# A change to a kernel

A Trainium2 kernel in Tile for eight cores. Each change is traced through the code before it is run; then its result is given, and at the end why.

## The inputs

From the reference program:

~~~python
kernel_name = 'mk_adj_preln_d2_adj_r2_3fe8db'
~~~

The reference program's inputs, by name, type and shape, before any split over the cores:

~~~text
x: bfloat16 [4096, 128]
adj: bfloat16 [4096, 4096]
L0_gnn_W_msg: bfloat16 [128, 128]
L0_gnn_b_msg: bfloat16 [128]
L0_gnn_W_ih: bfloat16 [384, 128]
L0_gnn_W_hh: bfloat16 [384, 128]
L0_gnn_b_ih: bfloat16 [384]
L0_gnn_b_hh: bfloat16 [384]
L1_gnn_beta: bfloat16 [1]
~~~

## The kernel

This version passes the check below.

~~~python
import re
import concourse.tile as tile
from concourse import mybir
BF = mybir.dt.bfloat16
F32 = mybir.dt.float32
ACTF = mybir.ActivationFunctionType
OP = mybir.AluOpType
ENG = mybir.EngineType
GROUPS = [list(range(8))]
CORES = ("core_a", "core_b", "hbm")
NEG = 1e9
N, D, T, R = 4096, 128, 4, 8
PW = 258
SAFE = 40.0
D_UNITS = [(0, 0), (0, 1), (1, 0), (1, 1), (1, 2), (3, 3)]
F_UNITS = [(0, 2), (0, 3), (1, 3), (2, 0), (2, 2), (2, 3), (3, 0), (3, 2)]
E_UNITS = [(t, q) for t in range(T) for q in range(T) if (t, q) not in D_UNITS + F_UNITS]
EF_UNITS = E_UNITS + F_UNITS
ORDER = """
    amax01 tr01@0 tr00@1 tr03@2 amax00 amax02 amax03 h_tr@3 amx0 tr02@4 ev03:ACT dg0:ACT ev02:ACT ev00:DVE xh
    ev01:DVE agg00@5 drow00 agg01 agg02 agg03 tr10@6 w_tr@2 tr11@1 aggc0:ACT h_cp w_cp amax11 ev10:DVE amb0@4 amax10
    agg10@0 msg0 tr13@3 ev11:ACT drow01 ambc0:DVE w_half amax13 relu0:ACT amax12 amx1 tr12@6 ev13:ACT gpre0 gate0
    dsub02:POOL tr20@2 rz0 ev12:ACT agg11 tr21@4 amax21 t1a0 w10:ACT v1a0 t1b0 nn0 ev20:ACT agg12 drow12 agg13
    wn0:POOL aggc1:ACT gpre1 v1b0:DVE amax22 msg1 amax23 dg1:DVE amax31 xn0:POOL ev21:ACT bst0 relu1:ACT tr22@1
    dsub03:POOL ev22:ACT tr23@5 bag0 gate1 amax20 agg20@3 amb1@6 pin00 uu0 sq0:ACT pwa0 agg21 rz1 ev23:ACT amax33
    pin10 agg22 tr32@2 w11:POOL amx2 pwb0 t1a1 agg23 drow11 v1a1 tr30@4 t1b1 n20:ACT nn1 v1b1:DVE tr31@0 ev32:DVE
    ambc1:ACT wn1:DVE amax30 xn1:POOL ntr0@1 aggc2:ACT msg2 gpre2 dg2:ACT bst1 ev30:ACT ncp0:DVE h20:POOL relu2:DVE
    snd0 bag1 tr33@5 gate2 pin01 ev31:ACT uu1 agg30@6 rz2 qcp0:DVE pwa1 ev33:ACT agg31 sq1:DVE pin11 w12:ACT t1a2
    v1a2 t1b2 pwb1 agg32 nn2 n21:ACT amb2@2 amax32 agg33 h21:DVE ntr1@1 wn2:DVE gpre3 amx3 v1b2:POOL xn2:DVE
    aggc3:ACT drow10 dg3:ACT ncp1:DVE bst2 snd1 ambc2:ACT bag2 msg3 pin02 oo0@4 relu3:ACT qcp1:ACT S001@3 uu2 pwa2
    sq2:DVE gate3 rz3 pin12 S000@0 amb3@5 t1a3 X001 oo1@1 S101@2 v1a3 w13:ACT pwb2 t1b3 ambc3:ACT S100@6 nn3 n22:DVE
    X000 ntr2@3 wn3:DVE O001 v1b3:POOL xn3:DVE h22:POOL S010@5 bst3 S110@0 ncp2:ACT qcp2:ACT snd2 bag3 pin03 uu3 X100
    S011@3 sq3:DVE pin13 X010 X101 S210@6 pwb3 dsub32:DVE X011 S111@5 O010 X110 O000 n23:DVE ntr3@2 dsub21:DVE pwa3
    S211@3 ncp3:ACT X210 S020@0 S121@2 S120@6 h23:POOL snd3 dsub13:DVE O011 qcp3:ACT X111 S311@5 drow33 X120
    dsub23:POOL O100 G020 dsub31:DVE X121 S021@6 dsub30:DVE X020 X311 O101 S031@2 G021 S331@0 X021 G031 S130@5 O110
    X211 S131@6 dsub22:POOL O120 X031 G130 S030@3 G131 X130 O020 X131 O111 S321@2 X331 G030 O121 O130 S300@5 dexp21
    O021 G321 G300 X030 S301@6 dsub20:POOL X300 G301 S310@0 O031 O131 S320@3 rc1 O030 S330@5 X301 fo1 S221@1 X310
    S200@6 so1 G320 X320 M210:POOL S230@0 rc0 fo0 X321 X330 G221 G200 O331 M211:POOL S220@4 O300 oo2@3 S201@2 G230
    so0 G220 dexp31 X221 X220 O330 O320 O301 wr1 X230 O321 O210 O211 G201 S231@5 X200 M310:DVE O220 G231 O221 O310
    M311:POOL O311 X201 X231 O230 O200 rc3 fo3 so3 O201 O231 rc2 fo2 so2 wr3
"""
def input_shard_spec():
    return {"x": (CORES, None), "adj": (CORES, None)}
class Plan:
    def __init__(self):
        self.items = {}
    def add(self, name, eng, dur, deps, fn=None, **kw):
        engs = eng if isinstance(eng, dict) else {eng: dur}
        self.items[name] = (next(iter(engs)), fn)
    def pool(self, name, bufs):
        pass
    def run(self):
        entries = [re.fullmatch(r"(\w+?)(?::([A-Z]+))?(?:@(\d))?", entry).groups() for entry in ORDER.split()]
        assert sorted(name for name, _, _ in entries) == sorted(n for n, (_, fn) in self.items.items() if fn)
        for name, eng, bank in entries:
            first, fn = self.items[name]
            self.bank = int(bank or 0)
            fn(eng or first)
def kernel(tc, ins, outs):
    nc = tc.nc
    out = outs[0]
    with (
        tc.sbuf_pool(name="const", bufs=1) as cp,
        tc.sbuf_pool(name="work", bufs=3) as wp,
        tc.sbuf_pool(name="prob", bufs=8) as pp,
        tc.psum_pool(name="pso", bufs=1) as po,
    ):
        hall = cp.tile([128, R, T * D], BF, name="hall")
        pieces = [cp.tile([128, R, PW], BF, name=f"piece{q}") for q in range(T)]
        oalls = [cp.tile([128, R, 2, D], BF, name=f"oall{q}") for q in range(T // 2)]
        banks = [po.tile([128, 512], F32, name=f"bank{k}") for k in range(7)]
        late = cp.tile([128, R, T * D], BF, name="late")
        with (
            tc.collective(replica_groups=GROUPS,
                          shared_outs=[hall[:]] + [p[:] for p in pieces] + [o[:] for o in oalls] + [late[:]],
                          sems=11) as cc,
        ):
          with tc.manual_schedule(engines={ENG.PE, ENG.DVE, ENG.Activation, ENG.Pool, ENG.SP}):
            def send_all(k, dst, src):
                inc = cc.remote_dma_broadcast_einops(dst, src, remote_sem=cc.sems[k], repeat="R p f -> S p R f")
                cc.wait_inc(cc.sems[k], inc, acquire=[dst])
            xt = cp.tile([128, T, D], BF, name="xt")
            nc.sync.dma_start(out=xt[:], in_=ins["x"].rearrange("(p t) d -> p t d", t=T))
            A = cp.tile([128, T, N], BF, name="A")
            adj_v = ins["adj"].rearrange("(p t) j -> t p j", t=T)
            def load_a(t, c):
                return nc.sync.dma_start(out=A[:, t, c * 2048:(c + 1) * 2048],
                                         in_=adj_v[t][:, c * 2048:(c + 1) * 2048])
            load_a(0, 0)
            load_a(0, 1)
            ones = cp.tile([128, 128], BF, name="ones")
            nc.vector.memset(ones[:], 1.0)
            wst = cp.tile([128, 7, 128], BF, name="wst")
            epst = cp.tile([128, 1], F32, name="epst")
            nc.vector.memset(epst[:], 1e-5)
            warm = cp.tile([128, 2], F32, name="warm")
            nc.scalar.activation(warm[:, 0:1], epst[:], ACTF.Sqrt)
            ident = cp.tile([128, 128], BF, name="ident")
            nc.gpsimd.memset(ident[:], 0.0)
            nc.gpsimd.affine_select(out=ident[:], in_=ident[:], compare_op=OP.not_equal, fill=1.0,
                                    base=0, pattern=[[-1, 128]], channel_multiplier=1)
            brow = cp.tile([128, 512], BF, name="brow")
            nc.vector.memset(brow[:], 0.0)
            bmc = cp.tile([128, 1], BF, name="bmc")
            beta = cp.tile([128, 1], BF, name="beta")
            nc.gpsimd.dma_start(out=brow[0:1, 0:384], in_=ins["L0_gnn_b_ih"][:].unsqueeze(0))
            nc.gpsimd.dma_start(out=brow[0:1, 384:512], in_=ins["L0_gnn_b_hh"][256:384].unsqueeze(0))
            nc.gpsimd.dma_start(out=brow[1:2, 0:256], in_=ins["L0_gnn_b_hh"][0:256].unsqueeze(0))
            nc.gpsimd.dma_start(out=bmc[:], in_=ins["L0_gnn_b_msg"][:].unsqueeze(1))
            nc.gpsimd.dma_start(out=beta[:], in_=ins["L1_gnn_beta"][:].unsqueeze(0).to_broadcast([128, 1]))
            mhalf = cp.tile([128, 4], F32, name="mhalf")
            nc.vector.memset(mhalf[:], -0.5)
            send = [cp.tile([128, PW], BF, name=f"send{t}") for t in range(T)]
            for _ in range(9):
                nc.tensor.matmul(banks[5][:], ones[:], ones[:].unsqueeze(1).to_broadcast([128, 4, 128]),
                                 start=True, stop=True)
            st = cp.tile([128, T, 6], F32, name="st")
            mv = cp.tile([128, T, 2], F32, name="mv")
            for t in range(T):
                nc.vector.bn_stats(st[:, t, :], xt[:, t, :])
            for t in range(T):
                nc.vector.bn_aggr(mv[:, t, :], st[:, t, :])
            sd = cp.tile([128, T], F32, name="sd")
            rstd = cp.tile([128, T], F32, name="rstd")
            nc.scalar.activation(sd[:], mv[:, :, 1], ACTF.Sqrt, bias=epst[:])
            xc = cp.tile([128, T, D], BF, name="xc")
            for t in (0, 1, 2):
                nc.vector.tensor_scalar(xc[:, t, :], xt[:, t, :], mv[:, t, 0:1], 0.0, op0=OP.subtract, op1=OP.max)
            nc.vector.reciprocal(rstd[:], sd[:])
            nc.vector.tensor_scalar(xc[:, 3, :], xt[:, 3, :], mv[:, 3, 0:1], 0.0, op0=OP.subtract, op1=OP.max)
            h = cp.tile([128, T, D], BF, name="h")
            nc.scalar.mul(h[:, 0, :], xc[:, 0, :], rstd[:, 0:1])
            nc.vector.tensor_scalar_mul(h[:, 1, :], xc[:, 1, :], rstd[:, 1:2])
            send_all(0, hall[:, :, 0:2 * D], h[:, 0:2, :].rearrange("p t d -> p (t d)"))
            nc.scalar.mul(h[:, 3, :], xc[:, 3, :], rstd[:, 3:4])
            last_h = nc.vector.tensor_scalar_mul(h[:, 2, :], xc[:, 2, :], rstd[:, 2:3])
            nc.scalar.activation(warm[:, 1:2], epst[:], ACTF.Tanh)
            send_all(10, hall[:, :, 2 * D:], h[:, 2:4, :].rearrange("p t d -> p (t d)"))
            for t in range(1, T):
                for c in range(2):
                    if (t, c) == (1, 1):
                        nc.sync.dma_start(out=wst[:, 0, :], in_=ins["L0_gnn_W_msg"][:, :])
                        nc.sync.dma_start(out=wst[:, 1:4, :], in_=ins["L0_gnn_W_ih"].rearrange("(p g) d -> p g d", g=3))
                        nc.sync.dma_start(out=wst[:, 4:7, :], in_=ins["L0_gnn_W_hh"].rearrange("(p g) d -> p g d", g=3))
                    ld = load_a(t, c)
                    tc.add_manual_dep(ld.ins, last_h.ins.name,
                                      mybir.DependencyInfo(mybir.DependencyClass.Sync, mybir.DependencyReason.DATA),
                                      reason="send first")
            for t in range(T):
                nc.gpsimd.memset(send[t][:, 128:130], 1.0)
            xh = cp.tile([128, T, D], F32, name="xh")
            wT = cp.tile([128, 7 * 128], BF, name="wT")
            bmf = cp.tile([128, 1], F32, name="bmf")
            bsc = cp.tile([128, 1], F32, name="bsc")
            sqb = cp.tile([128, 1], F32, name="sqb")
            flag = cp.tile([128, 1], mybir.dt.int32, name="flag")
            hT = cp.tile([128, T, 128], BF, name="hT")
            AT = cp.tile([128, T, T, R, 128], BF, name="AT")
            Av = A[:].rearrange("i t (r p q) -> i t r q p", r=R, q=T)
            x1 = cp.tile([128, T, D], F32, name="x1")
            qT = cp.tile([128, T, 128], BF, name="qT")
            am4 = cp.tile([128, T, 4], F32, name="am4")
            nam = cp.tile([128, T], F32, name="nam")
            Dr = cp.tile([128, len(D_UNITS), R, 128], BF, name="Dr")
            ET = cp.tile([128, len(EF_UNITS), R, 128], BF, name="ET")
            amB = cp.tile([128, T, 128], BF, name="amB")
            ob = cp.tile([128, T, D], BF, name="ob")
            rec = cp.tile([128, T], F32, name="rec")
            Ob = po.tile([128, 512], F32, name="Ob")
            O = [None, None, None, Ob[:, 0:129]]
            V = {}
            P = Plan()
            P.pool("tp", 4)
            P.pool("ch", 2)
            P.pool("P", 8)
            P.pool("EC", 3)
            P.pool("dT", 3)
            mm = lambda *a, **k: nc.tensor.matmul(*a, skip_group_check=True, **k)
            v, s, g_, pe = "DVE", "ACT", "POOL", "PE"
            def bank32():
                return banks[P.bank][:].rearrange("p (k i) -> p k i", k=4)
            def bank16():
                return banks[P.bank][:].bitcast(BF).rearrange("p (k i) -> p k i", k=8)
            def on(eng):
                return {v: nc.vector, g_: nc.gpsimd}[eng]
            def copy(eng, dst, src):
                if eng == v:
                    nc.vector.tensor_copy(dst, src)
                else:
                    nc.scalar.copy(dst, src)
            def w_tr(e):
                V["pw"] = bank16()
                for k in range(7):
                    nc.tensor.transpose(V["pw"][:, k, :], wst[:, k, :], ident[:])
            def w_cp(e):
                pw = V["pw"]
                copy(e, wT[:, 0:128], pw[:, 0, :])
                copy(e, wT[:, 128:512].rearrange("d (p g) -> d g p", g=3), pw[:, 1:4, :])
                copy(e, wT[:, 512:896].rearrange("d (p g) -> d g p", g=3), pw[:, 4:7, :])
            def w_half(e):
                nc.vector.tensor_scalar_mul(wT[:, 768:896], wT[:, 768:896], 0.5)
                nc.vector.tensor_scalar_mul(brow[0:1, 384:512], brow[0:1, 384:512], 0.5)
                nc.vector.tensor_scalar_mul(bsc[:], beta[:], 1.0 / NEG)
                nc.vector.tensor_mul(sqb[:], beta[:], beta[:])
                nc.vector.tensor_scalar(flag[:], sqb[:], SAFE * SAFE, None, op0=OP.is_gt)
                nc.vector.tensor_copy(bmf[:], bmc[:])
            def h_tr(e):
                V["ph"] = bank16()
                for t in range(T):
                    nc.tensor.transpose(V["ph"][:, t, :], h[:, t, :], ident[:])
            P.add("w_tr", pe, 0.46, [], w_tr, take="tp", release=11.1)
            P.add("w_cp", s, 0.9, ["w_tr"], w_cp, free=["w_tr"])
            P.add("w_half", v, 0.6, ["w_cp"], w_half, release=8.5)
            P.add("xh", v, 0.62, [], lambda e: nc.vector.scalar_tensor_tensor(
                xh[:], h[:], 0.5, xt[:], op0=OP.mult, op1=OP.add), release=5.2)
            P.add("h_tr", pe, 0.27, [], h_tr, take="tp", release=5.2)
            P.add("h_cp", v, 0.35, ["h_tr"], lambda e: copy(e, hT[:], V["ph"][:, 0:T, :]), free=["h_tr"])
            P.add("hall", "N0", 0.1, [], release=8.6)
            arrive = {(0, 0): 4.3, (0, 1): 5.6, (1, 0): 10.55, (1, 1): 12.9, (2, 0): 14.5, (2, 1): 16.1,
                      (3, 0): 17.7, (3, 1): 19.25}
            for (t, c), when in arrive.items():
                P.add(f"A{t}{c}", f"N{t}{c}", 0.1, [], release=when)
            def layer0(t):
                def tr(g):
                    def f(e):
                        ps = V["ps", t, g] = bank16()
                        for k in range(8):
                            nc.tensor.transpose(ps[:, k, :], Av[:, t, g * 2 + k % 2, k // 2, :], ident[:])
                    return f
                def ev(g):
                    return lambda e: copy(e, AT[:, t, :, g * 2:g * 2 + 2, :],
                                          V["ps", t, g][:].rearrange("p (q r) i -> p q r i", q=T))
                def agg(g):
                    def f(e):
                        if g == 0:
                            V["ch", t] = banks[P.bank]
                        for k in range(8):
                            q, r = k // 2, g * 2 + k % 2
                            nc.tensor.matmul(V["ch", t][:, 0:128], hall[:, r, q * D:(q + 1) * D], AT[:, t, q, r, :],
                                             start=(g == 0 and k == 0), stop=(g == 3 and k == 7))
                    return f
                for g in range(4):
                    P.add(f"tr{t}{g}", pe, 0.53, [f"A{t}{g // 2}"], tr(g), take="tp")
                    P.add(f"ev{t}{g}", {v: 0.6, s: 0.9}, 0, [f"tr{t}{g}"], ev(g), free=[f"tr{t}{g}"])
                for g in range(4):
                    P.add(f"agg{t}{g}", pe, 0.53, [f"ev{t}{g}", "hall"] + ([f"agg{t}{g - 1}"] if g else []), agg(g),
                          take="tp" if g == 0 else None)
                def w(name, width=128, dt=F32):
                    if (name, t) not in V:
                        V[name, t] = wp.tile([128, width], dt, name=name, bufs=4)
                    return V[name, t]
                def step(name, eng, dur, deps, fn, **kw):
                    P.add(f"{name}{t}", eng, dur, [f"{d}{t}" if f"{d}{t}" in P.items else d for d in deps],
                          fn, **kw)
                def aggc(e):
                    copy(e, w("aggT", 128, BF)[:], V["ch", t][:, 0:128])
                def msg(e):
                    mm(V["ch", t][:, 0:128], wT[:, 0:128], w("aggT")[:], start=True, stop=True)
                def gpre(e):
                    mm(Ob[:], ones[:], brow[:], start=True, stop=False)
                    mm(Ob[:, 0:256], hT[:, t, :], wT[:, 512:768], start=False, stop=False)
                    mm(Ob[:, 384:512], hT[:, t, :], wT[:, 768:896], start=False, stop=True)
                def relu(e):
                    if e == s:
                        nc.scalar.activation(w("msgT", 128, BF)[:], V["ch", t][:, 0:128], ACTF.Relu, bias=bmf[:])
                    else:
                        nc.vector.tensor_scalar(w("msgT", 128, BF)[:], V["ch", t][:, 0:128], bmf[:], 0.0,
                                                op0=OP.add, op1=OP.max)
                def gate(e):
                    mm(Ob[:, 0:384], w("msgT")[:], wT[:, 128:512], start=False, stop=True)
                def rz(e):
                    nc.scalar.activation(w("rz", 256)[:], Ob[:, 0:256], ACTF.Tanh, scale=0.5)
                def t1a(e):
                    nc.vector.scalar_tensor_tensor(w("t1")[:], w("rz")[:, 0:128], 1.0, Ob[:, 384:512],
                                                   op0=OP.add, op1=OP.mult)
                def t1b(e):
                    nc.vector.tensor_add(w("t1")[:], w("t1")[:], Ob[:, 256:384])
                def nn(e):
                    nc.scalar.activation(w("nn")[:], w("t1")[:], ACTF.Tanh)
                def w1(e):
                    if e == s:
                        nc.scalar.activation(w("w1")[:], w("rz")[:, 128:256], ACTF.Copy, bias=0.5, scale=-0.5)
                    else:
                        on(e).tensor_scalar(w("w1")[:], w("rz")[:, 128:256], -0.5, 0.5, op0=OP.mult, op1=OP.add)
                def v1a(e):
                    nc.vector.scalar_tensor_tensor(w("v1")[:], w("rz")[:, 128:256], 0.5, h[:, t, :],
                                                   op0=OP.mult, op1=OP.mult)
                def v1b(e):
                    on(e).tensor_add(w("v1")[:], w("v1")[:], xh[:, t, :])
                def wn(e):
                    on(e).tensor_mul(w("w1")[:], w("w1")[:], w("nn")[:])
                def xn(e):
                    on(e).tensor_add(x1[:, t, :], w("w1")[:], w("v1")[:])
                def bst(e):
                    nc.vector.bn_stats(w("st2", 6)[:], x1[:, t, :])
                def bag(e):
                    nc.vector.bn_aggr(w("mv2", 2)[:], w("st2")[:])
                def uu(e):
                    nc.vector.tensor_scalar(w("u")[:], x1[:, t, :], w("mv2")[:, 0:1], 0.0, op0=OP.subtract, op1=OP.max)
                def pin0(e):
                    nc.vector.tensor_scalar_add(w("pin", 2)[:, 0:1], w("mv2")[:, 1:2], 1e-5)
                def pwa(e):
                    nc.gpsimd.tensor_tensor(w("pout", 1)[:], w("pin")[:, 0:1], mhalf[:, 0:1], op=OP.pow)
                def sq(e):
                    if e == v:
                        nc.vector.scalar_tensor_tensor(w("usq")[:], w("u")[:], 1.0, w("u")[:], op0=OP.mult, op1=OP.mult,
                                                       accum_out=w("su", 1)[:])
                    else:
                        nc.scalar.activation(w("usq")[:], w("u")[:], ACTF.Square, accum_out=w("su", 1)[:])
                def pin1(e):
                    nc.vector.scalar_tensor_tensor(w("pin")[:, 1:2], w("pin")[:, 0:1], 1e-7, w("su")[:],
                                                   op0=OP.mult, op1=OP.add)
                def pwb(e):
                    nc.gpsimd.tensor_tensor(w("poun", 1)[:], w("pin")[:, 1:2], mhalf[:, 0:1], op=OP.pow)
                def n2(e):
                    if e == s:
                        nc.scalar.mul(w("n2", 128, BF)[:], w("u")[:], w("poun")[:])
                    else:
                        nc.vector.tensor_scalar_mul(w("n2", 128, BF)[:], w("u")[:], w("poun")[:])
                def h2(e):
                    if e == v:
                        nc.vector.tensor_scalar_mul(send[t][:, 0:128], w("u")[:], w("pout")[:])
                    elif e == g_:
                        nc.gpsimd.tensor_scalar(send[t][:, 0:128], w("u")[:], w("pout")[:], 0.0, op0=OP.mult, op1=OP.add)
                    else:
                        nc.scalar.mul(send[t][:, 0:128], w("u")[:], w("pout")[:])
                def ntr(e):
                    V["pn", t] = bank16()
                    nc.tensor.transpose(V["pn", t][:, 0, :], w("n2")[:], ident[:])
                def ncp(e):
                    copy(e, send[t][:, 130:258], V["pn", t][:, 0, :])
                def qcp(e):
                    if e == s:
                        nc.scalar.mul(qT[:, t, :], send[t][:, 130:258], bsc[:])
                    else:
                        nc.vector.tensor_scalar_mul(qT[:, t, :], send[t][:, 130:258], bsc[:])
                def snd(e):
                    send_all(1 + t, pieces[t][:], send[t][:])
                C = 2.0
                step("aggc", {s: 0.16, v: 0.2}, 0, [f"agg{t}3"], aggc, bias=C)
                step("msg", pe, 0.07, ["aggc", "w_cp"], msg, bias=C)
                step("gpre", pe, 0.48, ["h_cp", "w_half", f"agg{t}3"] + ([f"t1b{t - 1}"] if t else []), gpre, bias=C)
                step("relu", {v: 0.26, s: 0.25}, 0, ["msg", "w_half"], relu, bias=C, free=[f"agg{t}0"])
                step("gate", pe, 0.2, ["relu", "gpre"], gate, bias=C)
                step("rz", s, 0.26, ["gate"], rz, bias=C)
                step("t1a", v, 0.2, ["rz"], t1a, bias=C)
                step("t1b", v, 0.2, ["t1a"], t1b, bias=C)
                step("nn", s, 0.2, ["t1b"], nn, bias=C)
                step("w1", {v: 0.135, g_: 0.26, s: 0.2}, 0, ["rz"], w1, bias=C)
                step("v1a", v, 0.2, ["rz"], v1a, bias=C)
                step("v1b", {v: 0.2, g_: 0.41}, 0, ["v1a", "xh"], v1b, bias=C)
                step("wn", {v: 0.2, g_: 0.41}, 0, ["w1", "nn"], wn, bias=C)
                step("xn", {v: 0.2, g_: 0.41}, 0, ["wn", "v1b"], xn, bias=C)
                step("bst", v, 0.2, ["xn"], bst, bias=C)
                step("bag", v, 0.08, ["bst"], bag, bias=C)
                step("uu", v, 0.2, ["bag"], uu, bias=C)
                step("pin0", v, 0.07, ["bag"], pin0, bias=C)
                step("pwa", g_, 0.5, ["pin0"], pwa, bias=C)
                step("sq", {v: 0.22, s: 0.3}, 0, ["uu"], sq, bias=C)
                step("pin1", v, 0.07, ["pin0", "sq"], pin1, bias=C)
                step("pwb", g_, 0.5, ["pin1"], pwb, bias=C)
                step("n2", {v: 0.2, s: 0.29}, 0, ["pwb"], n2, bias=C)
                step("h2", {v: 0.2, s: 0.29, g_: 0.34}, 0, ["pwa", "uu"], h2, bias=C)
                step("ntr", pe, 0.07, ["n2"], ntr, take="tp", bias=C)
                step("ncp", {s: 0.16, v: 0.2}, 0, ["ntr"], ncp, free=[f"ntr{t}"], bias=C)
                step("qcp", {v: 0.16, s: 0.29}, 0, ["ncp"], qcp, bias=C)
                step("snd", g_, 0.3, ["h2", "ncp"], snd, bias=C)
                step("xfer", "Q", 1.47, ["snd"], None, release=18.3)
                step("got", f"N{t}", 0.35, ["xfer"], None)
                def amax(c):
                    def f(e):
                        junk = wp.tile([128, 1024], BF, name="junk", bufs=1)
                        nc.vector.tensor_scalar(junk[:], A[:, t, c * 1024:(c + 1) * 1024], -1.0, None,
                                                op0=OP.mult, op1=OP.min, accum_out=am4[:, t, c:c + 1])
                    return f
                def amx(e):
                    nc.vector.tensor_reduce(nam[:, t:t + 1], am4[:, t, :], op=OP.min, axis=mybir.AxisListType.X)
                def dg(e):
                    if e == s:
                        nc.scalar.mul(w("dg", 128, BF)[:], ident[:], nam[:, t:t + 1])
                    else:
                        nc.vector.tensor_scalar_mul(w("dg", 128, BF)[:], ident[:], nam[:, t:t + 1])
                def amb(e):
                    V["pb", t] = banks[P.bank]
                    nc.tensor.matmul(V["pb", t][:, 0:128], ones[:], w("dg")[:], start=True, stop=True)
                def ambc(e):
                    copy(e, amB[:, t, :], V["pb", t][:, 0:128])
                for c in range(4):
                    P.add(f"amax{t}{c}", v, 0.6, [f"A{t}{c // 2}"], amax(c))
                step("amx", v, 0.1, [f"amax{t}{c}" for c in range(4)], amx)
                step("dg", {v: 0.16, s: 0.29}, 0, ["amx"], dg)
                step("amb", pe, 0.07, ["dg"], amb, take="tp")
                step("ambc", {s: 0.16, v: 0.2}, 0, ["amb"], ambc, free=[f"amb{t}"])
            for t in range(T):
                layer0(t)
            cnt = [0] * T
            def unit(t, q):
                is_d, is_f = (t, q) in D_UNITS, (t, q) in F_UNITS
                def drow(e):
                    nc.gpsimd.tensor_scalar(Dr[:, D_UNITS.index((t, q)), :, :], Av[:, t, :, q, :], 1.0, nam[:, t:t + 1],
                                            op0=OP.mult, op1=OP.add)
                def dsub(e):
                    if is_f:
                        dst = ET[:, EF_UNITS.index((t, q)), :, :]
                    else:
                        V["dT", t, q] = wp.tile([128, R, 128], BF, name="dT", bufs=4)
                        dst = V["dT", t, q][:]
                    on(e).tensor_add(dst, AT[:, t, q, :, :],
                                         amB[:, t, :].unsqueeze(1).to_broadcast([128, R, 128]))
                def dexp(e):
                    nc.scalar.activation(ET[:, EF_UNITS.index((t, q)), :, :], V["dT", t, q][:], ACTF.Exp, scale=NEG)
                def smm(half):
                    def f(e):
                        S = V["S", t, q, half] = bank32()
                        for k in range(4):
                            r = half * 4 + k
                            nc.tensor.matmul(S[:, k, :], pieces[q][:, r, 130:258], qT[:, t, :],
                                             start=True, stop=not is_d)
                            if is_d:
                                nc.tensor.matmul(S[:, k, :], Dr[:, D_UNITS.index((t, q)), r, :], ident[:],
                                                 start=False, stop=True)
                    return f
                def ex(half):
                    def f(e):
                        S = V["S", t, q, half]
                        if is_f:
                            V["P", t, q, half] = pp.tile([128, 4, 128], BF, name="P")
                            nc.scalar.activation(V["P", t, q, half][:], S[:], ACTF.Exp, scale=NEG)
                        elif is_d:
                            V["P", t, q, half] = pp.tile([128, 4, 128], BF, name="P")
                            nc.scalar.activation(V["P", t, q, half][:], S[:], ACTF.Exp, scale=NEG)
                        else:
                            V["EC", t, q, half] = wp.tile([128, 4, 128], BF, name="EC", bufs=6)
                            nc.scalar.activation(V["EC", t, q, half][:], S[:], ACTF.Exp, scale=NEG)
                    return f
                def fadd(half):
                    def f(e):
                        nc.vector.tensor_add(V["S", t, q, half][:], V["S", t, q, half][:],
                                             ET[:, EF_UNITS.index((t, q)), half * 4:half * 4 + 4, :])
                    return f
                def pm(half):
                    def f(e):
                        V["P", t, q, half] = pp.tile([128, 4, 128], BF, name="P")
                        on(e).tensor_mul(V["P", t, q, half][:], V["EC", t, q, half][:],
                                             ET[:, EF_UNITS.index((t, q)), half * 4:half * 4 + 4, :])
                    return f
                def omm(half):
                    def f(e):
                        for k in range(4):
                            mm(O[t], V["P", t, q, half][:, k, :], pieces[q][:, half * 4 + k, 0:129],
                               start=(cnt[t] == 0), stop=(cnt[t] == 31))
                            cnt[t] += 1
                    return f
                u = f"{t}{q}"
                B = (T - t) * 0.6 + (T - q) * 0.1
                if is_d:
                    P.add(f"drow{u}", g_, 1.1, [f"amx{t}"], drow)
                elif is_f:
                    P.add(f"dsub{u}", {v: 0.6, g_: 2.07}, 0, [f"ambc{t}"] + [f"ev{t}{g}" for g in range(4)], dsub)
                else:
                    P.add(f"dsub{u}", {v: 0.6, g_: 2.07}, 0, [f"ambc{t}"] + [f"ev{t}{g}" for g in range(4)], dsub, take="dT")
                    P.add(f"dexp{u}", s, 0.95, [f"dsub{u}"], dexp, free=[f"dsub{u}"])
                for half in range(2):
                    x = f"{u}{half}"
                    P.add(f"S{x}", pe, 0.53 if is_d else 0.265, [f"qcp{t}", f"got{q}"] + ([f"drow{u}"] if is_d else []),
                          smm(half), take="tp", bias=B)
                    if is_f:
                        P.add(f"G{x}", v, 0.62, [f"S{x}", f"dsub{u}"], fadd(half), free=[f"S{x}"])
                        P.add(f"X{x}", s, 0.5, [f"G{x}"], ex(half), take="P")
                        P.add(f"O{x}", pe, 0.27, [f"X{x}", "t1b3" if t == 3 else f"oo{t}"], omm(half), free=[f"X{x}"])
                    elif is_d:
                        P.add(f"X{x}", s, 0.48, [f"S{x}"], ex(half), take="P", free=[f"S{x}"], bias=B)
                        P.add(f"O{x}", pe, 0.27, [f"X{x}", "t1b3" if t == 3 else f"oo{t}"], omm(half),
                              free=[f"X{x}"], bias=B)
                    else:
                        P.add(f"X{x}", s, 0.48, [f"S{x}"], ex(half), take="EC", free=[f"S{x}"], bias=B)
                        P.add(f"M{x}", {v: 0.34, g_: 1.11}, 0, [f"X{x}", f"dexp{u}"], pm(half), take="P", free=[f"X{x}"], bias=B)
                        P.add(f"O{x}", pe, 0.27, [f"M{x}", "t1b3" if t == 3 else f"oo{t}"], omm(half),
                              free=[f"M{x}"], bias=B)
            for t in range(T):
                for q in range(T):
                    unit(t, q)
            def fin(t):
                def oo(e):
                    O[t] = banks[P.bank][:, 0:129]
                def rc(e):
                    nc.vector.reciprocal(rec[:, t:t + 1], O[t][:, 128:129])
                def fo(e):
                    nc.vector.scalar_tensor_tensor(ob[:, t, :], O[t][:, 0:128], rec[:, t:t + 1], x1[:, t, :],
                                                   op0=OP.mult, op1=OP.add)
                def so(e):
                    send_all(5 + t, oalls[t // 2][:, :, t % 2, :], ob[:, t, :])
                def wr(e):
                    k = t // 2
                    nc.sync.dma_start(out=out.rearrange("(r p k t) d -> k p r t d", r=R, p=128, k=2)[k], in_=oalls[k][:])
                if t < 3:
                    P.add(f"oo{t}", f"V{t}", 0.0, [f"qcp{t}"], oo, take="tp")
                P.add(f"rc{t}", v, 0.08, [f"O{t}{q}{k}" for q in range(T) for k in range(2)], rc)
                P.add(f"fo{t}", v, 0.26, [f"rc{t}"], fo, free=[f"oo{t}"] if t < 3 else [])
                P.add(f"so{t}", g_, 0.3, [f"fo{t}"], so)
                P.add(f"xo{t}", "Q", 0.73, [f"so{t}"], None)
                if t % 2:
                    P.add(f"wr{t}", "SP", 0.9, [f"xo{t}", f"xo{t - 1}"], wr)
                    P.add(f"wq{t}", "Q", 1.46, [f"wr{t}"], None)
                    P.add(f"wz{t}", f"NZ{t}", 1.0, [f"wq{t}"], None)
            for t in range(T):
                fin(t)
            P.run()
          big = nc.values_load(flag[0:1, 0:1], min_val=0, max_val=1)
          with tc.If(big != 0):
            raw = AT[:].rearrange("p t q r i -> p (t q r i)")
            M = raw[:, 0:8192].bitcast(F32).rearrange("p (q r i) -> p q r i", q=T, r=R)
            Pr = raw[:, 8192:12288].rearrange("p (q r i) -> p q r i", q=T, r=R)
            PT = raw[:, 12288:16384].rearrange("p (q r i) -> p q r i", q=T, r=R)
            acc = banks[6][:, 0:129]
            mx = cp.tile([128, 1], F32, name="mx")
            for t in range(T):
                for q in range(T):
                    for half in range(2):
                        S = banks[2 * half + q % 2][:].rearrange("p (k i) -> p k i", k=4)
                        for k in range(4):
                            nc.tensor.matmul(S[:, k, :], qT[:, t, :], pieces[q][:, half * 4 + k, 130:258],
                                             start=True, stop=True)
                        nc.vector.scalar_tensor_tensor(M[:, q, half * 4:half * 4 + 4, :],
                                                       Av[:, t, half * 4:half * 4 + 4, q, :], nam[:, t:t + 1], S[:],
                                                       op0=OP.add, op1=OP.add)
                nc.vector.tensor_reduce(mx[:], raw[:, 0:8192].bitcast(F32), op=OP.max, axis=mybir.AxisListType.X)
                nc.vector.tensor_scalar_mul(mx[:], mx[:], -NEG)
                nc.scalar.activation(Pr, M, ACTF.Exp, bias=mx[:], scale=NEG)
                for q in range(T):
                    ps = banks[4 + q % 2][:].bitcast(BF).rearrange("p (k i) -> p k i", k=8)
                    for r in range(R):
                        nc.tensor.transpose(ps[:, r, :], Pr[:, q, r, :], ident[:])
                    nc.vector.tensor_copy(PT[:, q, :, :], ps[:])
                    for r in range(R):
                        mm(acc, PT[:, q, r, :], pieces[q][:, r, 0:129], start=(q + r == 0), stop=(q + r == T + R - 2))
                nc.vector.reciprocal(rec[:, t:t + 1], acc[:, 128:129])
                nc.vector.scalar_tensor_tensor(ob[:, t, :], acc[:, 0:128], rec[:, t:t + 1], x1[:, t, :],
                                               op0=OP.mult, op1=OP.add)
            send_all(9, late[:], ob[:].rearrange("p t d -> p (t d)"))
            nc.sync.dma_start(out=out.rearrange("(r p t) d -> p r (t d)", r=R, p=128), in_=late[:])
~~~

## The check

Each version is built for the chip and then run in the instruction-level simulator with its race detector on. The run must end, and the outputs must be finite and agree with the reference within bounds. A version can fail by a data race, a semaphore race, a deadlock, NaN or inf, wrong values, a read of memory that it has not written, or a refusal by the build. The simulator fills memory that was never written with NaN and refuses most reads of bytes that still belong to an earlier tile. Tile gives a tile its slot at its first write; tiles of one tag take their slots in the order in which the code first writes them, while other ready work may be reordered; a deadlock over slots is found when the kernel is built.

## Change 1, to the kernel above

~~~diff
--- before.py
+++ after.py
@@ -37,7 +37,7 @@
     O021 G321 G300 X030 S301@6 dsub20:POOL X300 G301 S310@0 O031 O131 S320@3 rc1 O030 S330@5 X301 fo1 S221@1 X310
     S200@6 so1 G320 X320 M210:POOL S230@0 rc0 fo0 X321 X330 G221 G200 O331 M211:POOL S220@4 O300 oo2@3 S201@2 G230
     so0 G220 dexp31 X221 X220 O330 O320 O301 wr1 X230 O321 O210 O211 G201 S231@5 X200 M310:DVE O220 G231 O221 O310
-    M311:POOL O311 X201 X231 O230 O200 rc3 fo3 so3 O201 O231 rc2 fo2 so2 wr3
+    M311:POOL O311 X201 X231 O230 O200 rc3 fo3 so3 O201 O231 rc2 fo2 so2 wr2 wr3
 """
 def input_shard_spec():
     return {"x": (CORES, None), "adj": (CORES, None)}
@@ -69,10 +69,11 @@
         pieces = [cp.tile([128, R, PW], BF, name=f"piece{q}") for q in range(T)]
         oalls = [cp.tile([128, R, 2, D], BF, name=f"oall{q}") for q in range(T // 2)]
         banks = [po.tile([128, 512], F32, name=f"bank{k}") for k in range(7)]
+        fold = cp.tile([64, R, 2, D], BF, name="fold")
         late = cp.tile([128, R, T * D], BF, name="late")
         with (
             tc.collective(replica_groups=GROUPS,
-                          shared_outs=[hall[:]] + [p[:] for p in pieces] + [o[:] for o in oalls] + [late[:]],
+                          shared_outs=[hall[:]] + [p[:] for p in pieces] + [o[:] for o in oalls] + [late[:], fold[:]],
                           sems=11) as cc,
         ):
           with tc.manual_schedule(engines={ENG.PE, ENG.DVE, ENG.Activation, ENG.Pool, ENG.SP}):
@@ -80,12 +81,19 @@
                 inc = cc.remote_dma_broadcast_einops(dst, src, remote_sem=cc.sems[k], repeat="R p f -> S p R f")
                 cc.wait_inc(cc.sems[k], inc, acquire=[dst])
             xt = cp.tile([128, T, D], BF, name="xt")
-            nc.sync.dma_start(out=xt[:], in_=ins["x"].rearrange("(p t) d -> p t d", t=T))
+            x_v = ins["x"].rearrange("(a e) d -> a e d", e=8)
+            xt_v = xt[:].rearrange("(a w) t d -> w a t d", w=2)
+            for k in range(2):
+                nc.sync.dma_start(out=xt_v[k][:, 0:3, :], in_=x_v[:, 3 * k:3 * k + 3, :])
+            nc.scalar.dma_start(out=xt[:, 3, :].rearrange("(a w) d -> a w d", w=2), in_=x_v[:, 6:8, :])
             A = cp.tile([128, T, N], BF, name="A")
-            adj_v = ins["adj"].rearrange("(p t) j -> t p j", t=T)
+            adj_v = ins["adj"].rearrange("(a e) j -> a e j", e=8)
+            def rows(t):
+                return slice(6, 8) if t == 3 else slice(t, t + 4, 3)
             def load_a(t, c):
-                return nc.sync.dma_start(out=A[:, t, c * 2048:(c + 1) * 2048],
-                                         in_=adj_v[t][:, c * 2048:(c + 1) * 2048])
+                cols = slice(c * 2048, (c + 1) * 2048)
+                return nc.sync.dma_start(out=A[:, t, cols].rearrange("(a w) j -> a w j", w=2),
+                                         in_=adj_v[:, rows(t), cols])
             load_a(0, 0)
             load_a(0, 1)
             ones = cp.tile([128, 128], BF, name="ones")
@@ -156,7 +164,7 @@
             flag = cp.tile([128, 1], mybir.dt.int32, name="flag")
             hT = cp.tile([128, T, 128], BF, name="hT")
             AT = cp.tile([128, T, T, R, 128], BF, name="AT")
-            Av = A[:].rearrange("i t (r p q) -> i t r q p", r=R, q=T)
+            Ae = A[:].rearrange("i t (r a e) -> i t r a e", r=R, e=8)
             x1 = cp.tile([128, T, D], F32, name="x1")
             qT = cp.tile([128, T, 128], BF, name="qT")
             am4 = cp.tile([128, T, 4], F32, name="am4")
@@ -225,7 +233,7 @@
                     def f(e):
                         ps = V["ps", t, g] = bank16()
                         for k in range(8):
-                            nc.tensor.transpose(ps[:, k, :], Av[:, t, g * 2 + k % 2, k // 2, :], ident[:])
+                            nc.tensor.transpose(ps[:, k, :], Ae[:, t, g * 2 + k % 2, :, rows(k // 2)], ident[:])
                     return f
                 def ev(g):
                     return lambda e: copy(e, AT[:, t, :, g * 2:g * 2 + 2, :],
@@ -397,7 +405,8 @@
             def unit(t, q):
                 is_d, is_f = (t, q) in D_UNITS, (t, q) in F_UNITS
                 def drow(e):
-                    nc.gpsimd.tensor_scalar(Dr[:, D_UNITS.index((t, q)), :, :], Av[:, t, :, q, :], 1.0, nam[:, t:t + 1],
+                    nc.gpsimd.tensor_scalar(Dr[:, D_UNITS.index((t, q)), :, :].rearrange("i r (a w) -> i r a w", w=2),
+                                            Ae[:, t, :, :, rows(q)], 1.0, nam[:, t:t + 1],
                                             op0=OP.mult, op1=OP.add)
                 def dsub(e):
                     if is_f:
@@ -480,6 +489,7 @@
             for t in range(T):
                 for q in range(T):
                     unit(t, q)
+            out_v = out.rearrange("(r a e) d -> a r e d", r=R, e=8)
             def fin(t):
                 def oo(e):
                     O[t] = banks[P.bank][:, 0:129]
@@ -489,20 +499,33 @@
                     nc.vector.scalar_tensor_tensor(ob[:, t, :], O[t][:, 0:128], rec[:, t:t + 1], x1[:, t, :],
                                                    op0=OP.mult, op1=OP.add)
                 def so(e):
-                    send_all(5 + t, oalls[t // 2][:, :, t % 2, :], ob[:, t, :])
+                    if t < 3:
+                        send_all(5 + t, oalls[t // 2][:, :, t % 2, :], ob[:, t, :])
+                    else:
+                        half = ob[:, t, :].rearrange("(a w) d -> w a d", w=2)
+                        for k in range(2):
+                            inc = cc.remote_dma_broadcast_einops(fold[:, :, k, :], half[k], remote_sem=cc.sems[8],
+                                                                 repeat="R p f -> S p R f")
+                        cc.wait_inc(cc.sems[8], 2 * inc, acquire=[fold[:]])
                 def wr(e):
-                    k = t // 2
-                    nc.sync.dma_start(out=out.rearrange("(r p k t) d -> k p r t d", r=R, p=128, k=2)[k], in_=oalls[k][:])
+                    if t == 3:
+                        nc.sync.dma_start(out=out_v[:, :, 6:8, :], in_=fold[:])
+                    else:
+                        n = 2 if t == 1 else 1
+                        lo = t + 1 - n
+                        part = oalls[t // 2][:, :, 0:n, :].rearrange("(a w) r t d -> w a r t d", w=2)
+                        for k in range(2):
+                            nc.sync.dma_start(out=out_v[:, :, 3 * k + lo:3 * k + lo + n, :], in_=part[k])
                 if t < 3:
                     P.add(f"oo{t}", f"V{t}", 0.0, [f"qcp{t}"], oo, take="tp")
                 P.add(f"rc{t}", v, 0.08, [f"O{t}{q}{k}" for q in range(T) for k in range(2)], rc)
                 P.add(f"fo{t}", v, 0.26, [f"rc{t}"], fo, free=[f"oo{t}"] if t < 3 else [])
                 P.add(f"so{t}", g_, 0.3, [f"fo{t}"], so)
                 P.add(f"xo{t}", "Q", 0.73, [f"so{t}"], None)
-                if t % 2:
-                    P.add(f"wr{t}", "SP", 0.9, [f"xo{t}", f"xo{t - 1}"], wr)
-                    P.add(f"wq{t}", "Q", 1.46, [f"wr{t}"], None)
-                    P.add(f"wz{t}", f"NZ{t}", 1.0, [f"wq{t}"], None)
+                if t:
+                    P.add(f"wr{t}", "SP", 0.9 if t == 3 else 1.3, [f"xo{t}"] + ([f"xo{t - 1}"] if t == 1 else []), wr)
+                    P.add(f"wq{t}", "Q", 0.76 if t == 3 else 1.5, [f"wr{t}"], None)
+                    P.add(f"wz{t}", f"NZ{t}", 1.4, [f"wq{t}"], None)
             for t in range(T):
                 fin(t)
             P.run()
@@ -521,9 +544,11 @@
                         for k in range(4):
                             nc.tensor.matmul(S[:, k, :], qT[:, t, :], pieces[q][:, half * 4 + k, 130:258],
                                              start=True, stop=True)
-                        nc.vector.scalar_tensor_tensor(M[:, q, half * 4:half * 4 + 4, :],
-                                                       Av[:, t, half * 4:half * 4 + 4, q, :], nam[:, t:t + 1], S[:],
-                                                       op0=OP.add, op1=OP.add)
+                        for k in range(4):
+                            r = half * 4 + k
+                            pair = lambda ap: ap.rearrange("i (a w) -> i a w", w=2)
+                            nc.vector.scalar_tensor_tensor(pair(M[:, q, r, :]), Ae[:, t, r, :, rows(q)], nam[:, t:t + 1],
+                                                           pair(S[:, k, :]), op0=OP.add, op1=OP.add)
                 nc.vector.tensor_reduce(mx[:], raw[:, 0:8192].bitcast(F32), op=OP.max, axis=mybir.AxisListType.X)
                 nc.vector.tensor_scalar_mul(mx[:], mx[:], -NEG)
                 nc.scalar.activation(Pr, M, ACTF.Exp, bias=mx[:], scale=NEG)
@@ -538,4 +563,7 @@
                 nc.vector.scalar_tensor_tensor(ob[:, t, :], acc[:, 0:128], rec[:, t:t + 1], x1[:, t, :],
                                                op0=OP.mult, op1=OP.add)
             send_all(9, late[:], ob[:].rearrange("p t d -> p (t d)"))
-            nc.sync.dma_start(out=out.rearrange("(r p t) d -> p r (t d)", r=R, p=128), in_=late[:])
+            late_v = late[:].rearrange("(a w) r (t d) -> w a r t d", w=2, t=T)
+            for k in range(2):
+                nc.sync.dma_start(out=out_v[:, :, 3 * k:3 * k + 3, :], in_=late_v[k][:, :, 0:3, :])
+                nc.sync.dma_start(out=out_v[:, :, 6 + k, :], in_=late_v[k][:, :, 3, :])
~~~

### Trace

**Step 1. The hunks.**
- ORDER: `wr2` is inserted before `wr3`.
- `fold`: new const tile [64, 8, 2, 128] BF, added to `shared_outs`; `sems=11` is unchanged.
- `xt` load: one DMA becomes two on sync (partition step 2) and one on scalar.
- `adj_v`, `rows`, `load_a`: new row order, still one DMA per (t, c).
- `Av` becomes `Ae` (r, a, e), read by the transposes, `drow` and the `If` block.
- `so`: t=3 sends two half broadcasts into `fold` on `cc.sems[8]` and waits for `2 * inc`.
- `wr`: three writers (t=1, 2, 3) through `out_v`.
- `If` block: the add is split into four per half; `late` leaves in four DMAs.

**Step 2. Is the new row map one-to-one and the same everywhere?** A core's 512 rows are 8a+e, with a in 0..63. Partition p = 2a+w.
- `rows(0)` = slice(0,4,3) gives e 0,3. `rows(1)` gives 1,4. `rows(2)` = slice(2,6,3) gives 2,5. `rows(3)` gives 6,7.
- So e = 3w+t for t<3 and e = 6+w for t=3; all eight values occur once.
- `xt_v[k][:, 0:3, :]` takes `x_v[:, 3*k:3*k+3, :]`, so w=k, t=0..2 holds e=3k+t. `xt[:, 3, :]` takes e=6,7 in w order.

The x and adjacency rows agree.

**Step 3. Columns.** `Ae[:, t, r, :, rows(q)]` runs a (step 8), then w (step 3 or 1): 64×2 = 128 columns, in order 2a+w. For q=2 the first columns are 2, 5, 10, 13; the last is 8·63+5 = 509. The transposed partition is therefore p=2a+w, as in `hall[:, r, q*D:(q+1)*D]` and `pieces[q][:, r, ...]`. `drow` writes `Dr` viewed as (a w) from the same pattern, so `Dr[..., r, :]` has the same column order. `amax` takes minima over whole rows, and order does not matter to it.

**Step 4. Operand rules for those reads.** Dim 0 of `Ae` stays the 128 partitions with a step of one row; a and w are element steps within a row, so the partition rule for engines holds. In `drow`, r (step 512) and a (step 8) collapse: 64·8 = 512, leaving two free dims. The transposes now take a [128, 64, 2] operand into `ps[:, k, :]` of 128 columns. Element counts match, and the warm-up matmul already gives PE a three-dim operand with a two-dim output. That shows the matmul path only; whether `transpose` itself tests rank is not printed.

**Step 5. DMA partitions.** `xt_v[k]` and `part[k]` put a in dim 0, stepping two partitions, and the later dims stay within a row. `A[:, t, cols].rearrange("(a w) j -> a w j", w=2)` and the `xt[:, 3, :]` load differ: dim 1 steps one whole partition. The Trainium skill's DMA engine page warns that the DGE takes the partition from dim 0 only and that a later whole-partition step lands inside the row. Does that bite here? The pattern is [2·row, 64], [row, 2], [1, n]; the first two dims fuse exactly to [row, 128], unlike the page's `(k p) f -> p k f`, which cannot fuse. Elements and order are identical after fusing. Whether the builder fuses is not shown, so this remains a risk. If it does not fuse, w=1 bytes would miss the odd partitions.

**Step 6. Who waits for the loads?** `bn_stats(st[:, t, :], xt[:, t, :])` reads all 128 partitions, so it depends on all three `xt` DMAs by Tile's tracking, the scalar one included. `load_a` still returns the instruction used by `ld.ins`; the manual edge to `last_h` remains. The adjacency bytes are whole before `amax` and `tr`: each (t, c) DMA covers all 128 partitions of its columns.

**Step 7. The `fold` send.** `half[k]` is [64, 128], source partitions 2a+k. The destination `fold[:, :, k, :]` is [64, 8, 128], matching `R p f -> S p R f` with p=64. Can the wait pass early on a mixture of increments? Both broadcasts add `inc` to `sems[8]`; `2 * inc` is the full total, so no partial count meets it. Index 8 is otherwise 5+3, now unused by `send_all`; the other sends use 0, 10, 1–4, 5–7 and 9. The two sends have the same shape, so the `inc` left from k=1 equals that of k=0. `acquire=[fold[:]]` covers both halves before `wr3` reads. The source is `ob[:, 3, :]`, after `fo3`.

**Step 8. Output coverage.**
- `wr1`: n=2, lo=0, k=0 writes e 0,1 and k=1 writes e 3,4, from `oalls[0]`.
- `wr2`: n=1, lo=2, writes e 2 and e 5 from `oalls[1][:, :, 0:1, :]`, filled by `so2`.
- `wr3`: e 6,7 from `fold`.

All eight are written once. `oalls[1][:, :, 1]` is no longer filled, and no line reads it. In ORDER `so1` and `so0` precede `wr1`, `so2` precedes `wr2`, and `so3` precedes `wr3`. `if t:` adds exactly wr1, wr2 and wr3, so the sorted assert balances; the added `wq2` and `wz2` have no fn.

**Step 9. `If` block.** `pair(M[:, q, r, :])` and `pair(S[:, k, :])` are [128, 64, 2], equal to the `Ae` slice. Only S is in PSUM, within the one-PSUM-input rule. `late_v[k]` writes e 3k..3k+2 and 6+k: six plus two rows. These DRAM writes overlap the `wr` writes, and Tile tracks them as write after write.

**Step 10. Space, in bytes per partition.**
- Shared tiles before: 8192+16512+8192+8192 = 41088.
- `A` and `AT`: 65536. `Dr` 12288, `ET` (10 units) 20480.
- Other const tiles: 18756. Const sum: 158148.
- `work`: 5172·4 = 20688, junk 2048, dT 8192, EC 6144. `prob` 8192. Sum: 45264.

That totals 203412. `fold` adds 8·2·128·2 = 4096, giving 207508; 32-byte rounding of small tiles adds about 1 KiB, near 208.5 thousand. The limit is about 208 KiB, so it fits by roughly 4.3 thousand bytes.

**Step 11. Weighing.** Mapping, columns, outputs, semaphore totals and space all close. The riskiest new access is the `(a w)` partition view in `load_a` and the `xt[:, 3, :]` load: if unfused it would give wrong values, or a refusal. Its exact fusion to 128 single-row partitions would close it only if the builder fuses, which is not shown. The strided source of the remote broadcast and the three-dim transpose are smaller builder risks. The forecast is a pass.

Verdict before the run: it passes the check (chance of passing: 70 in 100).

### Result

The version was refused by the build.

~~~text
AssertionError: matmul: the stationary operand (lhsT) lowers to [[16384, 128], [8, 64], [3, 2]], which must be a [K, M] pattern with exactly one free dimension (got 3 dims including the partition dim); slice or rearrange lhsT so its free dims merge (the compiler back end: "RHS AP can only have one free dimension")
~~~

## Trying a fix

The message prints the `lhsT` pattern whole: 128 partitions of pitch 16384 (`T * N`), then [8, 64], [3, 2]. It comes from `tr(g)`, where the changed line passes `Ae[:, t, g * 2 + k % 2, :, rows(k // 2)]`: a steps 8 over 64, w steps 3 over 2. Merging needs 8 = 2 * 3; for `rows(3)` it needs 8 = 2 * 1. So every q fails, a question Step 4 left open. A repair that keeps one transpose per block must give each q 128 columns of one step. Halving each transpose would place w in partition halves and double the transposes. A map does it alone: local rows 3p+t for t below 3, and 384+p for t=3, steps 3 and 1. Adjacent t=3 rows still suit `fold`. Loads, `drow`, writes and the `If` block must follow that map.

~~~diff
--- before.py
+++ after.py
@@ -82,17 +82,14 @@
                 cc.wait_inc(cc.sems[k], inc, acquire=[dst])
             xt = cp.tile([128, T, D], BF, name="xt")
-            x_v = ins["x"].rearrange("(a e) d -> a e d", e=8)
-            xt_v = xt[:].rearrange("(a w) t d -> w a t d", w=2)
-            for k in range(2):
-                nc.sync.dma_start(out=xt_v[k][:, 0:3, :], in_=x_v[:, 3 * k:3 * k + 3, :])
-            nc.scalar.dma_start(out=xt[:, 3, :].rearrange("(a w) d -> a w d", w=2), in_=x_v[:, 6:8, :])
+            x_v = ins["x"][:, :]
+            nc.sync.dma_start(out=xt[:, 0:3, :], in_=x_v[0:384, :].rearrange("(p t) d -> p t d", t=3))
+            nc.scalar.dma_start(out=xt[:, 3, :], in_=x_v[384:512, :])
             A = cp.tile([128, T, N], BF, name="A")
-            adj_v = ins["adj"].rearrange("(a e) j -> a e j", e=8)
+            adj_v = ins["adj"][:, :]
             def rows(t):
-                return slice(6, 8) if t == 3 else slice(t, t + 4, 3)
+                return slice(384, 512) if t == 3 else slice(t, 384, 3)
             def load_a(t, c):
                 cols = slice(c * 2048, (c + 1) * 2048)
-                return nc.sync.dma_start(out=A[:, t, cols].rearrange("(a w) j -> a w j", w=2),
-                                         in_=adj_v[:, rows(t), cols])
+                return nc.sync.dma_start(out=A[:, t, cols], in_=adj_v[rows(t), cols])
             load_a(0, 0)
             load_a(0, 1)
@@ -165,5 +162,5 @@
             hT = cp.tile([128, T, 128], BF, name="hT")
             AT = cp.tile([128, T, T, R, 128], BF, name="AT")
-            Ae = A[:].rearrange("i t (r a e) -> i t r a e", r=R, e=8)
+            Ae = A[:].rearrange("i t (r m) -> i t r m", r=R)
             x1 = cp.tile([128, T, D], F32, name="x1")
             qT = cp.tile([128, T, 128], BF, name="qT")
@@ -234,5 +231,5 @@
                         ps = V["ps", t, g] = bank16()
                         for k in range(8):
-                            nc.tensor.transpose(ps[:, k, :], Ae[:, t, g * 2 + k % 2, :, rows(k // 2)], ident[:])
+                            nc.tensor.transpose(ps[:, k, :], Ae[:, t, g * 2 + k % 2, rows(k // 2)], ident[:])
                     return f
                 def ev(g):
@@ -406,6 +403,5 @@
                 is_d, is_f = (t, q) in D_UNITS, (t, q) in F_UNITS
                 def drow(e):
-                    nc.gpsimd.tensor_scalar(Dr[:, D_UNITS.index((t, q)), :, :].rearrange("i r (a w) -> i r a w", w=2),
-                                            Ae[:, t, :, :, rows(q)], 1.0, nam[:, t:t + 1],
+                    nc.gpsimd.tensor_scalar(Dr[:, D_UNITS.index((t, q)), :, :], Ae[:, t, :, rows(q)], 1.0, nam[:, t:t + 1],
                                             op0=OP.mult, op1=OP.add)
                 def dsub(e):
@@ -490,5 +486,6 @@
                 for q in range(T):
                     unit(t, q)
-            out_v = out.rearrange("(r a e) d -> a r e d", r=R, e=8)
+            out_v = out.rearrange("(r m) d -> m r d", r=R)
+            out_lo = out_v[0:384].rearrange("(p t) r d -> p r t d", t=3)
             def fin(t):
                 def oo(e):
@@ -510,11 +507,9 @@
                 def wr(e):
                     if t == 3:
-                        nc.sync.dma_start(out=out_v[:, :, 6:8, :], in_=fold[:])
+                        nc.sync.dma_start(out=out_v[384:512].rearrange("(a w) r d -> a r w d", w=2), in_=fold[:])
                     else:
                         n = 2 if t == 1 else 1
                         lo = t + 1 - n
-                        part = oalls[t // 2][:, :, 0:n, :].rearrange("(a w) r t d -> w a r t d", w=2)
-                        for k in range(2):
-                            nc.sync.dma_start(out=out_v[:, :, 3 * k + lo:3 * k + lo + n, :], in_=part[k])
+                        nc.sync.dma_start(out=out_lo[:, :, lo:lo + n, :], in_=oalls[t // 2][:, :, 0:n, :])
                 if t < 3:
                     P.add(f"oo{t}", f"V{t}", 0.0, [f"qcp{t}"], oo, take="tp")
@@ -545,9 +540,7 @@
                             nc.tensor.matmul(S[:, k, :], qT[:, t, :], pieces[q][:, half * 4 + k, 130:258],
                                              start=True, stop=True)
-                        for k in range(4):
-                            r = half * 4 + k
-                            pair = lambda ap: ap.rearrange("i (a w) -> i a w", w=2)
-                            nc.vector.scalar_tensor_tensor(pair(M[:, q, r, :]), Ae[:, t, r, :, rows(q)], nam[:, t:t + 1],
-                                                           pair(S[:, k, :]), op0=OP.add, op1=OP.add)
+                        nc.vector.scalar_tensor_tensor(M[:, q, half * 4:half * 4 + 4, :],
+                                                       Ae[:, t, half * 4:half * 4 + 4, rows(q)], nam[:, t:t + 1], S[:],
+                                                       op0=OP.add, op1=OP.add)
                 nc.vector.tensor_reduce(mx[:], raw[:, 0:8192].bitcast(F32), op=OP.max, axis=mybir.AxisListType.X)
                 nc.vector.tensor_scalar_mul(mx[:], mx[:], -NEG)
@@ -564,6 +557,5 @@
                                                op0=OP.mult, op1=OP.add)
             send_all(9, late[:], ob[:].rearrange("p t d -> p (t d)"))
-            late_v = late[:].rearrange("(a w) r (t d) -> w a r t d", w=2, t=T)
-            for k in range(2):
-                nc.sync.dma_start(out=out_v[:, :, 3 * k:3 * k + 3, :], in_=late_v[k][:, :, 0:3, :])
-                nc.sync.dma_start(out=out_v[:, :, 6 + k, :], in_=late_v[k][:, :, 3, :])
+            late_v = late[:].rearrange("p r (t d) -> p r t d", t=T)
+            nc.sync.dma_start(out=out_lo, in_=late_v[:, :, 0:3, :])
+            nc.sync.dma_start(out=out_v[384:512], in_=late_v[:, :, 3, :])
~~~

Each stationary operand becomes 128 columns of step 3 or 1, one free dimension. Inputs, transposed columns and outputs share one map: rows 3p+t and 384+p cover 0 to 511 once, and `fold` partition a holds rows 384+2a and 385+2a. Space and semaphore totals stay. What the refusal hid remains open: the broadcast's source steps two partitions, and one wait counts two sends. That leaves moderate risk, but a pass is likelier. Chance of passing: 77 in 100.

The patched version passed the check.

The pass confirms one-step stationary operands and a consistent map through loads, transposes and outputs; the patched version was not run on a chip. It cures the fault and keeps `fold`, its two sends and `wr2`. It gives up the 8-row groups and the two-way split of the `xt` load, `wr1` and `wr2`. The `If` hunks were not tested alone, and whether the passing run entered that arm is not shown, so their values are not proven.

## Why change 1 failed

The rule is the message's own: a stationary operand may have one free dimension. The Trainium skill's TensorE page gives the role: a PE transpose is `out = in.T @ identity` and a matmul is `lhsT.T @ rhs`, so the data being transposed is the stationary operand.

Before the change, `Av[:, t, g * 2 + k % 2, k // 2, :]` protected the same call: one free dim, 128 columns of step 4.

On a chip. The build refuses this version, so no program exists and nothing reaches a chip.

The trace in hindsight. Step 4 went wrong. It found the [128, 64, 2] operand, then leaned on the warm-up matmul, which "already gives PE a three-dim operand". There the three-dim view, `ones[:].unsqueeze(1).to_broadcast([128, 4, 128])`, is the moving operand, and the stationary one is plain `ones[:]`. The comparison says nothing about the data of a transpose. Step 4 left the rank question open, and step 11 ranked it a smaller risk. Step 6 also reasons too broadly, without effect on the result: each `bn_stats` call reads only `xt[:, t, :]`, whose bytes come from the two sync loads for t below 3 and from the scalar load for t=3.

Asking which operand the data is, then testing whether its free dims merge, would have left that operand without support from the printed code and made it a leading risk; the rule itself is printed only in the message. The stationary operands of the passing code have one free dim: for example `wst[:, k, :]`, `h[:, t, :]`, `hall[:, r, q * D:(q + 1) * D]` and `Dr[:, D_UNITS.index((t, q)), r, :]`.

Step 5's doubt about the `(a w)` loads is not settled by these runs; the patched version has no such view in its loads. The strided source of the broadcast, step 11's other small risk, stayed in the patched version and passed.

To carry over. When a new row or column order reaches the stationary operand of a matmul, or the data of a PE transpose, which is its stationary operand, check that its free dims merge into one: the outer step must equal the inner step times the inner count. A multi-dim moving operand elsewhere is no evidence for it.
